# A change to a kernel

A Trainium2 kernel in raw Bass. Each change is traced through the code before it is run; then its result is given, and at the end why.

## The inputs

From the reference program:

~~~python
kernel_name = 'mk_xattn_seq_d4_seqx_r8_687a22'
~~~

The reference program's inputs, by name, type and shape:

~~~text
x: float32 [4, 256, 256]
ctx_2048: float32 [4, 64, 256]
mask_BxS2_ik0: int32 [4, 64]
mask_BxS2_bf1: bool [4, 64]
L0_xattn_q_w: float32 [256, 256]
L0_xattn_q_b: float32 [256]
L0_xattn_kv_w: float32 [256, 512]
L0_xattn_kv_b: float32 [512]
L0_xattn_out_w: float32 [256, 256]
L0_xattn_out_b: float32 [256]
L0_xattn_postnorm_w: float32 [256]
L0_xattn_mlp_w1: float32 [256, 1024]
L0_xattn_mlp_b1: float32 [1024]
L0_xattn_mlp_w2: float32 [1024, 256]
L0_xattn_mlp_b2: float32 [256]
L1_xattn_ln1_scale: float32 [256]
L1_xattn_ln1_offset: float32 [256]
L1_xattn_wq1: float32 [256, 2048]
L1_xattn_bq1: float32 [2048]
L1_xattn_wk1: float32 [256, 2048]
L1_xattn_bk1: float32 [2048]
L1_xattn_wv1: float32 [256, 2048]
L1_xattn_bv1: float32 [2048]
L1_xattn_wo1: float32 [2048, 256]
L1_xattn_bo1: float32 [256]
L1_xattn_bias_k1: float32 [1, 1, 16, 128]
L1_xattn_bias_v1: float32 [1, 1, 16, 128]
L1_xattn_ln2_scale: float32 [256]
L1_xattn_ln2_offset: float32 [256]
L1_xattn_wq2: float32 [256, 2048]
L1_xattn_bq2: float32 [2048]
L1_xattn_wk2: float32 [256, 2048]
L1_xattn_bk2: float32 [2048]
L1_xattn_wv2: float32 [256, 2048]
L1_xattn_bv2: float32 [2048]
L1_xattn_wo2: float32 [2048, 256]
L1_xattn_bo2: float32 [256]
L1_xattn_bias_k2: float32 [1, 1, 16, 128]
L1_xattn_bias_v2: float32 [1, 1, 16, 128]
L1_xattn_ln_mlp_scale: float32 [256]
L1_xattn_ln_mlp_offset: float32 [256]
L1_xattn_w_fc1: float32 [256, 1024]
L1_xattn_b_fc1: float32 [1024]
L1_xattn_w_fc2: float32 [1024, 256]
L1_xattn_b_fc2: float32 [256]
L2_xattn_ln1_w: float32 [256]
L2_xattn_ln1_b: float32 [256]
L2_xattn_q_w: float32 [256, 256]
L2_xattn_q_b: float32 [256]
L2_xattn_k_w: float32 [256, 256]
L2_xattn_k_b: float32 [256]
L2_xattn_v_w: float32 [256, 256]
L2_xattn_v_b: float32 [256]
L2_xattn_cproj_w: float32 [256, 256]
L2_xattn_cproj_b: float32 [256]
L2_xattn_ln2_w: float32 [256]
L2_xattn_ln2_b: float32 [256]
L2_xattn_fc_w: float32 [256, 1024]
L2_xattn_fc_b: float32 [1024]
L2_xattn_proj_w: float32 [1024, 256]
L2_xattn_proj_b: float32 [256]
L3_xattn_ln1_scale: float32 [256]
L3_xattn_ln1_offset: float32 [256]
L3_xattn_wq1: float32 [256, 2048]
L3_xattn_bq1: float32 [2048]
L3_xattn_wk1: float32 [256, 2048]
L3_xattn_bk1: float32 [2048]
L3_xattn_wv1: float32 [256, 2048]
L3_xattn_bv1: float32 [2048]
L3_xattn_wo1: float32 [2048, 256]
L3_xattn_bo1: float32 [256]
L3_xattn_bias_k1: float32 [1, 1, 16, 128]
L3_xattn_bias_v1: float32 [1, 1, 16, 128]
L3_xattn_ln2_scale: float32 [256]
L3_xattn_ln2_offset: float32 [256]
L3_xattn_wq2: float32 [256, 2048]
L3_xattn_bq2: float32 [2048]
L3_xattn_wk2: float32 [256, 2048]
L3_xattn_bk2: float32 [2048]
L3_xattn_wv2: float32 [256, 2048]
L3_xattn_bv2: float32 [2048]
L3_xattn_wo2: float32 [2048, 256]
L3_xattn_bo2: float32 [256]
L3_xattn_bias_k2: float32 [1, 1, 16, 128]
L3_xattn_bias_v2: float32 [1, 1, 16, 128]
L3_xattn_ln_mlp_scale: float32 [256]
L3_xattn_ln_mlp_offset: float32 [256]
L3_xattn_w_fc1: float32 [256, 1024]
L3_xattn_b_fc1: float32 [1024]
L3_xattn_w_fc2: float32 [1024, 256]
L3_xattn_b_fc2: float32 [256]
~~~

## The kernel

This version passes the check below. Parts that the changes do not touch are left out, as marked.

~~~python
import numpy as np
from contextlib import ExitStack
import concourse.bass as bass
from concourse import mybir
F32 = mybir.dt.float32
F32R = mybir.dt.float32r
I32 = mybir.dt.int32
U8 = mybir.dt.uint8
ACT = mybir.ActivationFunctionType
ALU = mybir.AluOpType
AX = mybir.AxisListType
P = 128
D = 256
DH = D // P
B = 4
S = 256
C = 64
TOK = B * S
# ... lines 19 to 25 left out
KEYS0 = S + C
# ... lines 27 to 32 left out
COLS = {}
# ... lines 34 to 43 left out
_col("L0_k_b", DH)
# ... lines 45 to 55 left out
NCOLS = sum(w for _, w in COLS.values())
# ... lines 57 to 73 left out
def build(nc, t):
    ctx = ExitStack()
    with ctx:
        def sb(name, shape, dt=F32):
            return ctx.enter_context(nc.sbuf_tensor(name, shape, dt))
        def sem(name):
            return ctx.enter_context(nc.semaphore(name))
# ... lines 81 to 85 left out
        cols = sb("cols", [P, NCOLS])
        brow = sb("brow", [P, len(ROWS), D])
        ident = sb("ident", [P, P])
        ones = sb("ones", [P, P])
        e16q = sb("e16q", [1, P])
        sums_of = sb("sums_of", [P, 2 * HD])
        qb0 = sb("qb0", [P, DH])
# ... lines 93 to 105 left out
        kinT = arena[:, 2048:4608].rearrange("p (d b n) -> p d b n", d=DH, b=B)
        w0 = arena[:, 4608:5632].rearrange("p (w d n) -> p w d n", w=2, d=DH)
# ... lines 108 to 110 left out
        prob0 = arena[:, 11776:11776 + 4 * 2 * KEYS0].rearrange("p (k n) -> p k n", k=4)
        x0 = arena[:, 14336:16384].rearrange("p (t n) -> p t n", t=TILES)
        HL = sb("HL", [P, DH, 2, KEYS0 + S], F32R)
        first_r = overlay("first_r", [P, 2 * 4 * KEYS0], F32R)
        late_slots = overlay("late_slots", [P, 2 * 4 * KEYS0 + 3 * VT0 * P], F32)
# ... lines 116 to 131 left out
        first_q = overlay("first_q", [P, 2 * 4 * 2 * S], F32R)
# ... lines 133 to 143 left out
        split_a = HL[:, :, :, :].rearrange("p m c n -> p (m c n)")
# ... lines 145 to 158 left out
        def pT0(n):
# ... lines 160 to 164 left out
            at = 2 * 4 * KEYS0 + (k - 5) * VT0 * P
            return late_slots[:, at:at + VT0 * P]
        mx = sb("mx", [P, 2, H])
        mx2 = sb("mx2", [P, 2, H])
        sm = sb("sm", [P, 2, H])
        rinv = sb("rinv", [P, 2, H])
        nb = sb("nb", [P, 2, 2])
        qT2 = arena[:, 4096:5120].rearrange("p (k m n) -> p k m n", k=2, m=4)
        inv2 = arena[:, 5120:5376]
        oT = sb("oT", [P, 2, DH, P])
        hid = arena[:, 0:4096].rearrange("p (k f n) -> p k f n", k=2, f=FT)
        hidL = arena_r[:, 0:4096].rearrange("p (k f n) -> p k f n", k=2, f=FT)
        hidH = arena_r[:, 5632:9728].rearrange("p (k f n) -> p k f n", k=2, f=FT)
        ps = ctx.enter_context(nc.psum_tensor("ps", [P, 8, 512], F32))
        spare_k = nc.dram_tensor("spare_k", (B, 2, 2, P, KEYS0), F32).ap()
        spare_q = nc.dram_tensor("spare_q", (B, 2, 2, P, S), F32).ap()
        in_vec = sem("in_vec")
        in_vw0 = sem("in_vw0")
# ... lines 183 to 188 stand in the diff
        in_l2 = sem("in_l2")
        in_ring = [sem(f"in_ring{i}") for i in range(RING)]
        stored = sem("stored")
        pool_set = sem("pool_set")
        consts_ready = sem("consts_ready")
        mask_ready = sem("mask_ready")
        kvd_ready = sem("kvd_ready")
        xb_ready = sem("xb_ready")
        proj_ps = sem("proj_ps")
        proj_act = sem("proj_act")
        proj_dve = sem("proj_dve")
        s0_ps = sem("s0_ps")
        nb_ready = sem("nb_ready")
        p0_ready = sem("p0_ready")
        hl_out = [sem(f"hl_out{i}") for i in range(2)]
        in_k0 = [sem(f"in_k0_{i}") for i in range(2)]
        in_q0 = [sem(f"in_q0_{i}") for i in range(2)]
        q0_set = sem("q0_set")
# ... lines 207 to 209 left out
        base_copied = sem("base_copied")
        hl_ready = sem("hl_ready")
        v0_ps = sem("v0_ps")
        v0_ready = sem("v0_ready")
# ... lines 214 to 274 left out
        def col(name, i=0, n=1):
            at = COLS[name][0] + i
            return cols[:, at:at + n]
# ... lines 278 to 283 left out
                bank, half = f // 2, f % 2
            return ps[:, bank, half * 256:(half + 1) * 256]
        TURN_M = ((7, 7), (7, 7), (4, 7), (7, 7))
        SCORES = ((0, 1), (2, 5))
        def turn_bank(l, b):
            return TURN_M[l][b] if b < 2 else 4
        JOBS = [("kc", m) for m in range(4)] + [("vc", b) for b in range(B)]
        NJ = len(JOBS)
        def step0(n):
            return n // 16, 4 * (n // 8 % 2) + n % 4, n // 4 % 2
        def base0_out(t):
            bank = 7 - t if t < 4 else 7
            return ps[:, bank, 0:S] if t % 2 else ps[:, bank, 0:KEYS0]
        def v0_out(b, j):
            if j < 2:
                return ps[:, 7 if b else 3, 256 * j:256 * j + 256]
            return ps[:, 7 if b else 2, 0:P]
        block = ctx.enter_context(nc.Block())
# ... lines 302 to 314 stand in the diff
                sp.dma_start(w1[:, :, :], t["w1"][l]).then_inc(in_w1, 16)
                sp.dma_start(w2[:, :, :], t["w2"][l]).then_inc(in_w2, 16)
            def load_keys(a):
                if a >= 2:
                    sp.wait_ge(wq_ready, (a - 1) * H)
                sp.dma_start(lnb[:, a % 2, :, 0:D], t["lnb"][a]).then_inc(in_ln, 16)
                for h in range(H):
                    n = a * H + h
                    if n >= RING:
                        sp.wait_ge(vw_ps, n - RING + 1)
                        sp.wait_ge(vpart_ready, n - RING + 1)
                    sp.dma_start(ring[:, n % RING, :], t["heads"][a, h]).then_inc(in_ring[n % RING], 16)
            def spread0(b, m):
                q = 2 * b + m
                for w, (spare, at) in enumerate(((spare_k, slice(0, KEYS0)), (spare_q, slice(KEYS0, KEYS0 + S)))):
                    sp.wait_ge(hl_ready, 2 * q + w + 1)
                    sp.dma_start(spare[b, m].rearrange("c p n -> p c n"), HL[:, m, :, at].bitcast(F32))\
                        .then_inc(hl_out[w], 16)
# ... lines 333 to 337 left out
                sp.dma_start(K0[96:97, m, :, 0:C].bitcast(F32),
                             mask0[96:97, b * C:(b + 1) * C].bitcast(F32).unsqueeze(1).broadcast_to([1, 4, C]))\
                    .then_inc(in_k0[m], 16)
                sp.wait_ge(hl_out[0], 16 * (q + 1))
                for block, part in enumerate((0, 1, 0)):
                    sp.dma_start(K0[32 * block:32 * block + 32, m, :, :].bitcast(F32),
                                 spare_k[b, m, part].rearrange("(j q) n -> q j n", j=4)).then_inc(in_k0[m], 16)
                sp.wait_ge(hl_out[1], 16 * (q + 1))
                for block, part in enumerate((0, 0, 1)):
                    for e in range(2):
                        at = 32 * block + 16 * e
                        sp.dma_start(Q0[at:at + 16, m, :, e, :].bitcast(F32),
                                     spare_q[b, m, part].rearrange("(j e q) n -> e q j n", j=4, e=2)[e])\
                            .then_inc(in_q0[m], 16)
            sp.wait_ge(q0_set, 1)
            sp.dma_start(K0[96:97, :, :, :].bitcast(F32).rearrange("p m j n -> p (m j n)"),
                         first_q[0:1, 0:2 * 4 * KEYS0].bitcast(F32)).then_inc(row_set, 16)
            sp.wait_ge(pool_set, 1)
# ... lines 356 to 362 stand in the diff
            sp.dma_start(x[:, :, :], t["x"]).then_inc(in_w0, 16)
            sp.dma_start(brow[:, :, :], t["brow"]).then_inc(in_w0, 16)
            load_mlp(0)
            for b in range(1, B):
                spread0(b, 0)
                spread0(b, 1)
            sp.wait_ge(s0_ps, TILES * PAIRS)
            load_keys(0)
            load_mlp(1)
            load_keys(1)
            sp.wait_ge(vw_ps, 2 * H)
            sp.wait_ge(vpart_ready, 2 * H)
            sp.dma_start(wp2, t["wp2"]).then_inc(in_l2, 16)
            sp.dma_start(vw2, t["vw2"]).then_inc(in_l2, 16)
            sp.wait_ge(rows_done, rows_before("M1"))
            sp.dma_start(ctxD, t["ctxD"]).then_inc(in_l2, 16)
            load_mlp(2)
            sp.wait_ge(rows_done, rows_before("M2"))
# ... lines 381 to 387 left out
        @block.gpsimd
        def _(pool):
            g = nc.gpsimd
            g.memset(ones[:, :], 1.0).then_inc(pool_set, 1)
            g.memset(V0, 0.0).then_inc(pool_set, 1)
            g.memset(ident[:, :], 0.0).then_inc(pool_set, 1)
            g.memset(e16q[:, :], 0.0).then_inc(pool_set, 1)
            g.memset(sums_of[:, :], 0.0).then_inc(pool_set, 1)
            pool.wait_ge(pool_set, 5)
            g.affine_select(out=ident[:, :], in_=ident[:, :], compare_op=ALU.not_equal, fill=1.0,
                            base=0, pattern=[[-1, P]], channel_multiplier=1).then_inc(pool_set, 1)
            g.memset(e16q[:, :].rearrange("p (q r) -> p q r", q=4)[:, :, HD:HD + 1], 1.0).then_inc(pool_set, 1)
            g.memset(lnb[:, :, 1, D:D + 1], 1.0).then_inc(pool_set, 1)
            g.memset(sums_of[0:C, 0:HD], 1.0).then_inc(pool_set, 1)
            pool.wait_ge(pool_set, 9)
            g.memset(sums_of[C:P, HD:2 * HD], 1.0).then_inc(pool_set, 1)
            pool.wait_ge(pool_set, 10)
            g.memset(neg_half[:, :], -0.5).then_inc(consts_ready, 1)
# ... lines 406 to 412 stand in the diff
                if n >= 2:
                    pool.wait_ge(kv_ps, n - 1)
                g.tensor_copy(wkH[:, k, :], ring[:, slot, 0:D]).then_inc(wk_step, 1)
                pool.wait_ge(wk_step, n + 1)
                g.tensor_tensor(ring_r[:, slot, 0:D], ring[:, slot, 0:D], wkH[:, k, :].bitcast(F32), ALU.subtract)\
                    .then_inc(wk_split, 1)
            def keys(a, heads):
                scale, shift = lnb[:, a % 2, 0, 0:D], lnb[:, a % 2, 1, 0:D]
                for h in heads:
                    n = a * H + h
                    k = n % 2
                    if h == 0:
                        pool.wait_ge(in_ln, 16 * (a + 1))
                        g.tensor_tensor(shift, shift, scale, ALU.subtract).then_inc(g_ready, 1)
                    pool.wait_ge(in_ring[n % RING], 16 * (n // RING + 1))
                    if n >= 2:
                        pool.wait_ge(wq_ready, n - 1)
                    g.tensor_tensor(u[:, k, :], ring[:, n % RING, 512:768], scale, ALU.mult).then_inc(u_ready, 1)
# ... lines 431 to 437 left out
                    else:
                        pool.wait_ge(vacc_ready, n)
                        g.tensor_tensor(vacc[:, :], vacc[:, :], vpart[:, k, :], ALU.add).then_inc(vacc_ready, 1)
            def split_weights(l, j):
                c, high = j // 2, j % 2 == 0
                part = slice(c % 2 * 512, c % 2 * 512 + 512)
                two = slice(2 * (c - 4), 2 * (c - 4) + 2)
# ... lines 445 to 453 left out
                else:
                    pool.wait_ge(w_step, 8 * l + c + 1)
                    g.tensor_tensor(wL, w, wH.bitcast(F32), ALU.subtract).then_inc(w_split, 1)
# ... lines 457 to 461 left out
            for n in range(TILES * PAIRS):
                pool.wait_ge(rinv0_ready, n + 1)
                w = prob0[:, n % 4, :].rearrange("p (e c) -> p e c", e=2)
                g.tensor_tensor(w, w, rinv[:, n % 2, 0:2].unsqueeze(2).broadcast_to([P, 2, KEYS0]), ALU.mult)\
# ... lines 466 to 476 left out
                if n == 8:
                    pool.wait_ge(ctx_step, 1)
                    g.tensor_tensor(ctxL[:, :, :], ctxT[:, 0, :, :], ctxH[:, :, :].bitcast(F32), ALU.subtract)\
# ... lines 480 to 483 left out
            def tokens(a):
                for n in range(TILES):
# ... lines 486 to 491 left out
                    g.tensor_tensor(x[:, n, :], x[:, n, :], crow[:, :], ALU.add).then_inc(xb_ready, 1)
# ... lines 493 to 503 left out
            def mlp_rows(l, name):
                for b in range(B):
# ... lines 506 to 511 left out
                    for pair in range(FT // 2):
                        two = slice(2 * pair, 2 * pair + 2)
                        pool.wait_ge(hid_ready, (l * B + b) * FT + 2 * pair + 2)
                        g.tensor_tensor(hidL[:, (b + 1) % 2, two, :], hid[:, (b + 1) % 2, two, :], hidH[:, b % 2, two, :].bitcast(F32),
                                        ALU.subtract).then_inc(hidL_ready, 1)
# ... lines 517 to 560 left out
        def _(pe):
            mm = nc.tensor.matmul
            def project():
                for n, (kind, i) in enumerate(JOBS):
# ... lines 565 to 567 left out
                    if kind == "kc":
                        for d in range(DH):
                            mm(o[:, 0:B * C], wp2[:, d, 512 + i * P:512 + (i + 1) * P], ctxT[:, 0, d, :],
                               start=(d == 0), stop=False)
                        mm(o[:, 0:B * C], e16q[:, :], mask2[:, :], start=False, stop=True).then_inc(proj_ps, 1)
                    else:
                        for d in range(DH):
                            mm(o[:, 0:D], ctxD[:, d, i, :], vw2[:, 0, d, :], start=(d == 0), stop=False)
                        mm(o[:, 0:D], ones[0:1, :], bo[:, 4, :], start=False, stop=True).then_inc(proj_ps, 1)
            def turn_m(l, b):
# ... lines 578 to 581 left out
                for d in range(DH):
                    for u in range(2):
                        at = d * 256 + u * P
                        last = nc.tensor.transpose(ps[:, turn_bank(l, b), at:at + P],
                                                   z[:, k, u, d * P:(d + 1) * P], ident[:, :])
                last.then_inc(zmT_ps, 1)
            def up(l, b, fs):
# ... lines 589 to 593 left out
                for f in fs:
                    if b >= 1 and f % 2 == 0:
                        pe.wait_ge(hid_ready, (n - 1) * FT + f + 2)
                    block = slice(f * P, (f + 1) * P)
                    o = up_slot(l, b, f)
                    for d in range(DH):
                        mm(o, w1H[:, d, block], hH[:, k, d, :], start=(d == 0), stop=False)
                        mm(o, w1H[:, d, block], hL[:, k, d, :], start=False, stop=False)
                        last = mm(o, w1L[:, d, block], hH[:, k, d, :], start=False, stop=(d == 1))
# ... lines 603 to 605 left out
            def down(l, b):
# ... lines 607 to 611 left out
                for u in range(2):
                    at = slice(u * P, (u + 1) * P)
                    for f in range(FT):
# ... lines 615 to 617 left out
                        mm(o, hidH[:, k, f, at], w2H[:, f, :], start=(f == 0), stop=False)
                        mm(o, hidH[:, k, f, at], w2L[:, f, :], start=False, stop=False)
                        last = mm(o, hidL[:, 1 - k, f, at], w2H[:, f, :], start=False, stop=(f == FT - 1))
                last.then_inc(f2_ps, 1)
            def attend0():
                N = TILES * PAIRS
                def base(t):
                    b, m, w = t // 4, t // 2 % 2, t % 2
                    if t == 1:
                        pe.wait_ge(w0_scaled, 1)
                    for d in range(DH):
                        last = mm(base0_out(t), w0[:, w, d, m * P:(m + 1) * P], kinT[:, d, b, C * w:KEYS0],
                                  start=(d == 0), stop=(d == 1))
                    last.then_inc(base_ps, 1)
                def values_of(b, j):
                    o = v0_out(b, j)
                    if j < 2:
                        for v in range(2):
                            for d in range(DH):
                                at = C * j + v * P
                                last = mm(o[:, v * P:(v + 1) * P], kinT[:, d, b, at:at + P], vw0[:, d, :, j, :],
                                          start=(d == 0), stop=(d == 1))
                    else:
                        for d in range(DH):
                            mm(o[0:C, 0:P], kinT[:, d, b, S:KEYS0], vw0[:, d, :, 0, :], start=(d == 0), stop=(d == 1))
                            last = mm(o[C:P, 0:P], kinT[:, d, b, 0:C], vw0[:, d, :, 1, :], start=(d == 0), stop=(d == 1))
                    last.then_inc(v0_ps, 1)
                def scores(n):
# ... lines 646 to 652 left out
                    if n == 1:
                        pe.wait_ge(v0_ready, 3)
                    if n >= 2:
                        pe.wait_ge(p0_ready, n - 1)
                    for e in range(2):
                        last = mm(ps[:, 2 * (n % 2) + e, 0:KEYS0], Q0[0:97, m, j, e, u * P:(u + 1) * P],
                                  K0[0:97, m, j, :], start=True, stop=True)
                    last.then_inc(s0_ps, 1)
                def turn(n):
                    pe.wait_ge(w0_pool, n + 1)
                    if n == 0:
                        pe.wait_ge(hl_ready, 4)
# ... lines 665 to 670 left out
                def values(n, chunks):
                    if chunks[0] == 0:
                        pe.wait_ge(pt0_ready, n + 4)
                        if n % 16 == 0:
                            pe.wait_ge(v0_ready, 3 * (n // 16) + 3)
                        if n % 8 == 0 and n > 0:
                            pe.wait_ge(o0_ready, n // 8)
                    for c in chunks:
                        for i in range(n, n + 4):
                            b, r, u = step0(i)
                            at = slice(32 * (r % 4), 32 * (r % 4) + 32)
                            last = mm(ps[at, 6, u * P:(u + 1) * P], V0[:, b, c, r, :], pT0(i)[:, c * P:(c + 1) * P],
                                      start=(c == 0), stop=(c == VT0 - 1))
                    if chunks[-1] == VT0 - 1:
                        last.then_inc(pv0_ps, 1)
                def output(g):
                    if g == 0:
                        pe.wait_ge(in_w0, 16 * 4)
                    pe.wait_ge(o0_ready, 2 * (g // 2 + 1))
                    bank = 6 if g == TILES - 2 else 7
                    for d in range(DH):
# ... lines 692 to 700 stand in the diff
                        base(t)
                    elif step == 2 and more:
                        pe.wait_ge(hl_ready, t + 1)
                        base(t + 1)
                    elif step == 5 and b >= 1:
                        if more:
                            pe.wait_ge(hl_ready, t + 2)
                        output(2 * (b - 1))
                    elif step == 6 and b >= 1:
                        pe.wait_ge(rows_done, 2 * (b - 1) + 1)
                        output(2 * (b - 1) + 1)
                    elif step == 8 and more:
                        if b >= 1:
                            pe.wait_ge(rows_done, 2 * b)
                        else:
                            pe.wait_ge(hl_ready, t + 2)
                        base(t + 2)
                    elif step == 10 and more:
                        pe.wait_ge(hl_ready, t + 3)
                        base(t + 3)
                    elif step == 12 and more:
                        pe.wait_ge(hl_ready, t + 4)
                        values_of(b + 1, 0)
                    elif step == 13 and more:
                        values_of(b + 1, 1)
                    elif step == 14 and more:
                        pe.wait_ge(v0_ready, 3 * (b + 1) + 2)
# ... lines 728 to 739 stand in the diff
                    if 3 <= i < N + 3:
                        turn(i - 3)
                    if i == N + 3:
                        values(N - 4, range(VT0))
                    elif i >= 7 and i % 16 in CHUNKS:
                        start, first, end = CHUNKS[i % 16]
                        values(i - (i - start) % 16 - 7, range(first, end))
                    if i < N:
                        aside(i % 16, i // 16)
                    if i == N - 1:
                        turn_m(0, 0)
                    elif i == N:
                        pe.wait_ge(p0_ready, N - 1)
                        up(0, 0, range(0, 4))
                    elif i == N + 1:
                        pe.wait_ge(p0_ready, N)
                        turn_m(0, 1)
                        up(0, 0, range(4, FT))
# ... lines 758 to 760 left out
            def heads_kv(a, h):
# ... lines 762 to 770 left out
                for d in range(DH):
                    at = slice(d * P, (d + 1) * P)
                    mm(ps[:, k, 0:B * C], wkH[:, k, at], ctxH[:, d, :], start=(d == 0), stop=False)
                    mm(ps[:, k, 0:B * C], wkH[:, k, at], ctxL[:, d, :], start=False, stop=False)
                    mm(ps[:, k, 0:B * C], ring_r[:, n % RING, at], ctxH[:, d, :], start=False, stop=(d == 1))
                for d in range(DH):
                    last = mm(ps[:, k, 256:512], w[:, 256 + d * P:256 + (d + 1) * P], ctxT[:, h % 2, d, :],
                              start=(d == 0), stop=(d == 1))
                last.then_inc(kv_ps, 1)
            def turn_z(tile, n):
                k, at = tile % 2, 256 if tile == 1 else 0
# ... lines 782 to 784 left out
                for d in range(DH):
                    last = nc.tensor.transpose(ps[:, 7, at + d * P:at + (d + 1) * P],
                                               z[:, k, 0, d * P:(d + 1) * P], ident[:, :])
                last.then_inc(zT_ps, 1)
            def keys(a, seq):
                l, i = ATTN[a]
                def products(h):
# ... lines 792 to 797 left out
                    for d in range(DH):
                        for p, (c, e) in enumerate(PASSES):
                            last = mm(ps[:, 2 + k, d * B * C:(d + 1) * B * C], wq[:, k, c, d * P:(d + 1) * P], KT[:, k, e, :],
# ... lines 801 to 808 left out
                    for g in range(2):
                        last = mm(ps[:, 4 + k, g * D:(g + 1) * D], VT[:, k, g * P:(g + 1) * P],
# ... lines 811 to 819 left out
            def tokens(a, seq):
                base = seq * TILES
                pe.wait_ge(a_act, H * (a + 1))
                def constant_row():
                    pe.wait_ge(vacc_ready, H * (a + 1))
                    mm(ps[:, 6, 0:D], ones[:, :], vacc[:, :], start=True, stop=False)
                    mm(ps[:, 6, 0:D], ones[0:1, :], bo[:, a, :], start=False, stop=True).then_inc(crow_ps, 1)
                def scores(g):
# ... lines 828 to 834 left out
                    sl = slice(2 * (b % 2), 2 * (b % 2) + 2)
                    for half in range(2):
                        cols_of = slice(4 * half, 4 * half + 4)
                        for d in range(DH):
                            last = mm(ps[:, SCORES[k][half], :], hT[:, k, d, 0:P],
# ... lines 840 to 852 left out
                def output(g):
# ... lines 854 to 859 left out
                    for c in range(PAIRS):
                        last = mm(ps[:, 6, 0:D], pT[:, k, c, :], VW[:, b, c, :], start=(c == 0), stop=(c == PAIRS - 1))
# ... lines 862 to 892 left out
            def attend2(seq):
# ... lines 894 to 899 left out
                def queries(g):
# ... lines 901 to 903 left out
                    for m in range(4):
                        for d in range(DH):
                            last = mm(ps[:, 4, m * P:(m + 1) * P], wp2[:, d, m * P:(m + 1) * P], hT[:, g % 2, d, 0:P],
                                      start=(d == 0), stop=(d == 1))
                    last.then_inc(q_ps, 1)
                def scores(g):
# ... lines 910 to 913 left out
                    for m in range(4):
                        for s in range(2):
                            at = slice(C * s, C * s + C)
                            last = mm(ps[:, s, m * P:(m + 1) * P], qT2[at, k, m, :], KC[at, m, b, :], start=True, stop=True)
# ... lines 918 to 926 left out
                def values(g):
# ... lines 928 to 931 left out
                    for s in range(2):
                        for w in range(2):
                            for m in range(4):
                                c = 4 * s + m
                                at = slice(32 * m, 32 * m + 32)
                                what = VC[:, b, c, :, :].rearrange("p e c -> p (e c)") if w == 0 else sums_of[:, :]
                                last = mm(ps[at, 2, w * D + s * P:w * D + (s + 1) * P], what, pT[:, k, c, :],
                                          start=True, stop=True)
                    last.then_inc(pv_ps, 1)
                def output(g):
# ... lines 942 to 944 left out
                    for d in range(DH):
                        last = mm(ps[:, 3, 0:D], oT[:, g % 2, d, :], vw2[:, 1, d, :], start=(d == 0), stop=(d == 1))
# ... lines 947 to 975 left out
                    if 1 <= i <= TILES:
                        values(i - 1)
                    if i == TILES + 1:
                        up(2, 0, range(4, FT))
                        output(TILES - 1)
            def mlp(l):
                base = l * B
                for i in range(1, B + 1):
                    if i == 1 and l == 2:
                        up(l, i, range(0, 6))
                        pe.wait_ge(rows_done, rows_before(f"M{l}"))
                        up(l, i, range(6, FT))
                    elif i < B:
                        up(l, i, range(FT))
                    elif l % 2 == 0:
                        pe.wait_ge(hid_ready, (base + B - 1) * FT + 4)
                        heads_kv(l, 0)
                        heads_kv(l, 1)
# ... lines 994 to 1000 stand in the diff
            tokens(0, 0)
            keys(1, 1)
            tokens(1, 1)
            mlp(1)
            attend2(2)
            mlp(2)
            keys(2, 3)
            tokens(2, 3)
            keys(3, 4)
            tokens(3, 4)
            mlp(3)
        def job_out(eng, copy, n):
            kind, i = JOBS[n]
            o = ps[:, n % 7, :]
            if kind == "kc":
                c = COLS["L2_k_b"][0] + i
                for j in range(4):
                    at = slice(32 * j, 32 * j + 32)
                    last = copy(KC[at, i, :, j % 2 * C:(j % 2 + 1) * C], o[at, 0:B * C].rearrange("p (b n) -> p b n", b=B),
                                cols[at, c:c + 1])
                return last
            ov = o[:, 0:D].rearrange("p (r e c) -> p r e c", r=PAIRS, e=2)
            copy(VC[0:C, i, :, 0, 0:HD], ov[0:C, :, 0, :], None)
            return copy(VC[C:P, i, :, 1, 0:HD], ov[C:P, :, 1, :], None)
        @block.scalar
        def _(act):
            a_ = nc.scalar.activation
            def copy(out, in_, bias):
                if bias is None:
                    return a_(out, in_, ACT.Copy)
# ... lines 1031 to 1037 stand in the diff
                act.wait_ge(base_ps, t + 1)
                if b >= 1:
                    act.wait_ge(hl_out[w], 16 * (2 * (b - 1) + m + 1))
                if t == 1:
                    act.wait_ge(w0_scaled, 2)
                a_(HL[:, m, 0, at], base0_out(t), ACT.Identity,
                   bias=qb0[:, m:m + 1] if w else col("L0_k_b", m)).then_inc(base_copied, 1)
            def values_of0(b, j):
                act.wait_ge(v0_ps, 3 * b + max(j, 1) + 1)
                o = v0_out(b, j)
                if j < 2:
                    last = a_(V0[:, b, 3 * j:3 * j + 2, :, HD * j:HD * j + HD],
                              o.rearrange("p (t r c) -> p t r c", t=2, r=PAIRS), ACT.Copy)
                else:
                    a_(V0[0:C, b, 2, :, 0:HD], o[0:C, 0:P].rearrange("p (r c) -> p r c", r=PAIRS), ACT.Copy)
                    last = a_(V0[C:P, b, 2, :, HD:2 * HD], o[C:P, 0:P].rearrange("p (r c) -> p r c", r=PAIRS), ACT.Copy)
                last.then_inc(v0_ready, 1)
            def exp0(n):
# ... lines 1056 to 1060 left out
                for e in range(2):
                    last = a_(prob0[:, n % 4, e * KEYS0:(e + 1) * KEYS0], ps[:, 2 * (n % 2) + e, 0:KEYS0], ACT.Exp,
                              bias=nb[:, n % 2, e:e + 1], scale=-1.0, accum_out=sm[:, n % 2, e:e + 1])
                last.then_inc(p0_ready, 1)
            def values0(half):
# ... lines 1066 to 1069 left out
                a_(oT0[:, b % 2, :, d, :], ps[:, 6, 0:2 * P].rearrange("p (u n) -> p u n", u=2), ACT.Identity,
                   bias=col("L0_v_b", d)).then_inc(o0_ready, 1)
# ... lines 1072 to 1075 left out
            def turned_m(l, b):
# ... lines 1077 to 1079 left out
                for dst in (hT, hH):
                    for d in range(DH):
                        last = a_(dst[:, k, d, :], ps[:, turn_bank(l, b), d * 256:(d + 1) * 256], ACT.Identity,
                                  scale=col(scale, d), bias=col(offset, d))
                last.then_inc(hm_ready, 1)
            def gelus(l, b, fs):
                n = l * B + b
                _, _, bias, gelu = MLP[l]
                for f in fs:
                    if f % 2 == 0:
                        act.wait_ge(f1_ps, n * FT + f + 2)
                    a_(hidH[:, b % 2, f, :], up_slot(l, b, f), gelu, bias=col(bias, f))
                    a_(hid[:, (b + 1) % 2, f, :], up_slot(l, b, f), gelu, bias=col(bias, f)).then_inc(hid_ready, 1)
                    if f == FT // 2 - 1 and 1 <= b < B - 1:
                        turned_m(l, b + 1)
            N = TILES * PAIRS
            for t in range(4):
                base0(t)
# ... lines 1098 to 1109 stand in the diff
                        values_of0(b + 1, 1)
                    elif step == 14:
                        values_of0(b + 1, 2)
                if i == N - 1:
                    turned_m(0, 0)
                elif i == N + 1:
                    gelus(0, 0, range(0, 4))
                    turned_m(0, 1)
                elif i == N + 2:
                    gelus(0, 0, range(4, FT))
                if i >= 12 and i % 16 in (13, 4):
                    values0((i - 12) // 8)
                elif i == N + 3:
                    values0(TILES - 1)
            def plus_one(n):
                at = 256 if n % TILES == 1 else 0
                act.wait_ge(zT_ps, n + (2 if n % TILES == 0 else 1))
                a_(hT[:, n % 2, :, 0:P], ps[:, 7, at:at + D].rearrange("p (d n) -> p d n", d=DH), ACT.Identity,
                   bias=ones[:, 0:1]).then_inc(h_ready, 1)
            def scaled(n, scale, offset, bank=7):
                k = n % 2
                act.wait_ge(zT_ps, n + 1)
                for d in range(DH):
                    last = a_(hT[:, k, d, 0:P], ps[:, bank, d * P:(d + 1) * P], ACT.Identity,
                              scale=col(scale, d), bias=col(offset, d))
# ... lines 1135 to 1140 left out
            def keys(a, seq):
# ... lines 1142 to 1144 left out
                for step in range(H + 1):
                    n = a * H + step
                    k = n % 2
                    if step < H:
# ... lines 1149 to 1157 left out
                        a_(vpart[:, k, :], ring[:, n % RING, WO:WO + D], ACT.Copy, scale=col(f"{l}_bias_v{i}", step))\
                            .then_inc(vpart_ready, 1)
                    if step >= 1:
                        n, h = n - 1, step - 1
                        k = n % 2
                        act.wait_ge(a_ps, n + 1)
                        slots = slice(0, 4, 3) if h % 2 == 0 else slice(1, 3)
# ... lines 1165 to 1169 left out
                    if step == 1:
# ... lines 1171 to 1235 left out
            tokens(1, 1)
            mlp(1)
            attend2(2)
            mlp(2)
            keys(2, 3)
            tokens(2, 3)
            keys(3, 4)
            tokens(3, 4)
            mlp(3)
        @block.vector
        def _(dve):
            v = nc.vector
            steps = [0]
            def link(ins):
                steps[0] += 1
                ins.then_inc(dve_step, 1)
                dve.wait_ge(dve_step, steps[0])
            def copy(out, in_, bias):
# ... lines 1254 to 1264 stand in the diff
            link(v.tensor_copy(mask_f[:, :], mask_i[:, :]))
# ... lines 1266 to 1280 stand in the diff
                    dve.wait_ge(p0_ready, n - 1)
                j = 2 * (n % 2)
                v.tensor_reduce(nb[:, n % 2, :], ps[:, j:j + 2, 0:KEYS0], AX.X, ALU.min).then_inc(nb_ready, 1)
            def copy0(n):
                dve.wait_ge(t0_ps, n + 1)
                if n >= 8:
                    dve.wait_ge(pv0_ps, (n - 8) // 4 + 1)
                v.tensor_copy(pT0(n), ps[:, 4:6, :].rearrange("p q n -> p (q n)")[:, 0:VT0 * P]).then_inc(pt0_ready, 1)
            def invert0(n):
                k = n % 2
                dve.wait_ge(p0_ready, n + 1)
                if n >= 2:
                    dve.wait_ge(w0_pool, n - 1)
                v.reciprocal(rinv[:, k, 0:2], sm[:, k, 0:2]).then_inc(rinv0_ready, 1)
            def rows0(g):
                dve.wait_ge(o_ps, g + 1)
                dve.wait_ge(xb_ready, g + 1)
                bank = 6 if g == TILES - 2 else 7
                v.tensor_tensor(x0[:, g, :], ps[:, bank, 256:512], x0[:, g, :], ALU.add).then_inc(rows_done, 1)
            def spread(src, k, u, rms):
                if rms:
                    link(v.tensor_tensor_reduce(sq[:, 0:D], src, src, 1.0 / D, 0.0, ALU.mult, ALU.add, mv[:, k, u, 1:2]))
# ... lines 1303 to 1305 left out
                return v.tensor_scalar(var[:, k, u:u + 1], mv[:, k, u, 1:2], 1e-6 if rms else 1e-5, None, ALU.add)
            def normalise(dst, src, k, u, rms):
                if rms:
                    return v.tensor_scalar(dst, src, rstd[:, k, u:u + 1], None, ALU.mult)
                return v.tensor_scalar(dst, src, mv[:, k, u, 0:1], rstd[:, k, u:u + 1], ALU.subtract, ALU.mult)
# ... lines 1311 to 1318 left out
                if b >= 2:
                    dve.wait_ge(zmT_ps, l * B + b - 1)
                elif l >= 1:
                    dve.wait_ge(zT_ps, (1, 2, 4)[l - 1] * TILES + TILES - 1 + b)
                dve.wait_ge(rstd_ready, norms_before(f"M{l}") + b + 1)
                for u in range(2):
                    last = normalise(z[:, k, u, :], src[:, 2 * b + u, :], k, u, rms)
                last.then_inc(zm_ready, 1)
            def mlp_split(l, b):
                dve.wait_ge(hm_ready, l * B + b + 1)
                v.tensor_tensor(hL[:, b % 2, :, :], hT[:, b % 2, :, :], hH[:, b % 2, :, :].bitcast(F32), ALU.subtract)\
                    .then_inc(hs_ready, 1)
            N = TILES * PAIRS
            for i in range(N + 3):
                step, b = i % 16, i // 16
                if step in (6, 7) and 1 <= b < B:
                    rows0(2 * (b - 1) + (0 if step == 6 else 1))
                if i < N:
# ... lines 1337 to 1343 stand in the diff
                if i == 50:
                    dve.wait_ge(rows_done, 2)
                    mlp_spread(0, 0)
                elif i == 52:
                    dve.wait_ge(rows_done, 4)
                    mlp_spread(0, 1)
                elif i in (56, 58):
                    mlp_z(0, (i - 56) // 2)
                elif i == N:
                    mlp_split(0, 0)
            def weights(a, h):
                l, i = ATTN[a]
                n = a * H + h
                k = n % 2
                dve.wait_ge(in_ring[n % RING], 16 * (n // RING + 1))
                if h == 0:
                    dve.wait_ge(g_ready, a + 1)
                link(v.tensor_tensor_reduce(sq[:, :], ring[:, n % RING, 2 * D:WO], lnb[:, a % 2, 1, :], 1.0 / D, 0.0,
                                            ALU.mult, ALU.add, rho[:, k:k + 1]))
# ... lines 1363 to 1365 left out
                link(v.tensor_scalar(wq[:, k, 0, :], u[:, k, :], rho[:, k:k + 1], None, ALU.add))
                v.scalar_tensor_tensor(wq[:, k, 1, :], u[:, k, :], rho[:, k:k + 1], wq[:, k, 0, :].bitcast(F32),
                                       ALU.add, ALU.subtract).then_inc(wq_ready, 1)
            def keys_rest(a, h):
                n = a * H + h
                dve.wait_ge(v_ready, n + 1)
                v.scalar_tensor_tensor(KT[:, n % 2, 1, :], ps[:, n % 2, 0:B * C], kvd[:, 0, n:n + 1],
                                       KT[:, n % 2, 0, :].bitcast(F32), ALU.add, ALU.subtract).then_inc(k_rest, 1)
            def mlp(l):
                base = l * B
                def add(b):
                    dve.wait_ge(f2_ps, base + b + 1)
                    dve.wait_ge(xb_ready, TILES * XB_AT[f"M{l}"] + 2 * b + 2)
                    v.tensor_tensor(x[:, 2 * b:2 * b + 2, :], ps[:, 5:7, 0:D], x[:, 2 * b:2 * b + 2, :], ALU.add)\
                        .then_inc(rows_done, 1)
                mlp_split(l, 1)
                for b in range(B):
# ... lines 1383 to 1387 left out
                    if b >= 1:
                        if b + 1 < B:
                            mlp_split(l, b + 1)
                        add(b - 1)
# ... lines 1392 to 1398 left out
                add(B - 1)
# ... lines 1400 to 1432 left out
            def tokens(a, seq):
                base = seq * TILES
                def softmax(g):
# ... lines 1436 to 1439 left out
                    part = [slice(0, H // 2), slice(H // 2, H)]
                    def of(stats, half):
                        return stats[:, k, part[half]].unsqueeze(2).broadcast_to([P, H // 2, C])
                    for half in range(2):
# ... lines 1444 to 1448 left out
                        v.scalar_tensor_tensor(pm[half], of(mx, half), 0.0, main[half], ALU.max, ALU.subtract)\
# ... lines 1450 to 1457 left out
                    v.tensor_reduce(sm[:, k, part[0]], pm[0], AX.X, ALU.add)
                    dve.wait_ge(e_ready, n + 1)
                    link(v.tensor_reduce(sm[:, k, part[1]], pm[1], AX.X, ALU.add))
                    link(v.tensor_tensor(sm[:, k, :], sm[:, k, :], prob[:, k, H * C:PN], ALU.add))
# ... lines 1462 to 1464 left out
                def add(g):
                    dve.wait_ge(o_ps, TILES + base + g + 1)
                    dve.wait_ge(xb_ready, TILES * XB_AT[f"T{a}"] + g + 1)
                    v.tensor_tensor(x[:, g, :], ps[:, 6, 0:D], x[:, g, :], ALU.add).then_inc(rows_done, 1)
                for g in range(TILES):
# ... lines 1470 to 1483 left out
                    if g >= 2:
                        add(g - 2)
                if a % 2 == 1:
                    add(TILES - 2)
                    add(TILES - 1)
                else:
                    first_tiles(a + 1, seq + 1, lambda: add(TILES - 2))
                    add(TILES - 1)
            def attend2(seq):
# ... lines 1493 to 1498 left out
                def queries(g):
                    dve.wait_ge(q_ps, g + 1)
                    v.tensor_tensor(qT2[:, g % 2, :, :], ps[:, 4, :].rearrange("p (m n) -> p m n", m=4),
                                    col("L2_q_b", 0, 4).unsqueeze(2).broadcast_to([P, 4, P]), ALU.add)\
# ... lines 1503 to 1510 left out
                for i in range(TILES + 2):
                    if i >= 2:
                        values(i - 2)
                    if i < TILES:
# ... lines 1515 to 1520 left out
                        v.tensor_tensor(pm, main, mj.unsqueeze(3).broadcast_to([P, 2, H // 2, C]), ALU.subtract)\
# ... lines 1522 to 1526 left out
                    if i >= 2:
# ... lines 1528 to 1530 left out
                        v.tensor_tensor(x[:, g, :], ps[:, 3, 0:D], x[:, g, :], ALU.add).then_inc(rows_done, 1)
# ... lines 1532 to 1573 left out
def _layout(i):
# ... lines 1575 to 1579 left out
    kinT = _halves(np.ascontiguousarray(kin.reshape(B * KEYS0, D).T)).reshape(P, DH, B, KEYS0)
# ... lines 1581 to 1583 left out
    cols = np.zeros((P, NCOLS), f)
    for name, (at, n) in COLS.items():
        if name == "zero":
            continue
        if name == "L0_k_b":
# ... lines 1589 to 1597 left out
        cols[:, at:at + n] = v
# ... lines 1599 to 1607 left out
    return {
        "ctxT": np.stack([_halves(cT), _halves(cTs)], axis=1),
        "ctxD": _halves(cD).reshape(P, DH, B, 2 * C),
        "kinT": kinT,
        "x": np.ascontiguousarray(i["x"].reshape(TILES, P, D).transpose(1, 0, 2)),
        "cols": cols,
# ... lines 1614 to 1616 left out
        "w0": np.stack([_halves(np.ascontiguousarray(kvw[:, :, 0])), _halves(i["L0_q_w"])], axis=1),
# ... lines 1618 to 1628 left out
def kernel(**inputs):
# ... lines 1630 to 1640 left out
    out = nc.dram_tensor("out_0_dram", (B, S, D), F32, kind="ExternalOutput").ap()
# ... lines 1642 to 1645 left out
~~~

## The check

Each version is built for the chip and then run in the instruction-level simulator with its race detector on. The run must end, and the outputs must be finite and agree with the reference within bounds. A version can fail by a data race, a semaphore race, a deadlock, NaN or inf, wrong values, a read of memory that it has not written, or a refusal by the build. The simulator fills memory that was never written with NaN and refuses most reads of bytes that still belong to an earlier tile. The race detector takes semaphore waits and drains, with what follows from them, as order. Queue order serves between TensorE's matmuls and transposes, except in the row-tile case below; on another engine it does not order a compute instruction's write after an earlier compute instruction's read, whatever the distance. It also counts as data races, when nothing orders them, two engines on one PSUM bank and 32-partition quadrant, reads included; two matmuls from different row tiles of one tiling mode into one bank and quadrant; and two Pool instructions in which different Q7 cores both read or both write the same 16 partitions, the cores being counted from each operand's start partition. A wait on an engine's compute instruction covers its earlier compute instructions. Most reads of SBUF or PSUM bytes last written under another tensor's name are refused, padding included.

## Change 1, to the kernel above

~~~diff
--- before.py
+++ after.py
@@ -183,6 +183,9 @@
         in_kin = sem("in_kin")
         in_w0 = sem("in_w0")
         in_base = sem("in_base")
+        in_w0q = sem("in_w0q")
+        in_cols = sem("in_cols")
+        in_kin1 = sem("in_kin1")
         in_w1 = sem("in_w1")
         in_w2 = sem("in_w2")
         in_ln = sem("in_ln")
@@ -302,13 +305,15 @@
         SEQ = (0, 1, 3, 4)
         @block.sync
         def _(sp):
-            sp.dma_start(w0, t["w0"]).then_inc(in_base, 16)
             sp.dma_start(kinT[:, :, 0, :], t["kinT"][:, :, 0, :]).then_inc(in_base, 16)
-            sp.dma_start(cols[:, :], t["cols"]).then_inc(in_vec, 16)
+            sp.dma_start(w0[:, 0, :, :], t["w0"][:, 0, :, :]).then_inc(in_base, 16)
+            sp.dma_start(w0[:, 1, :, :], t["w0"][:, 1, :, :]).then_inc(in_w0q, 16)
+            sp.dma_start(cols[:, :], t["cols"]).then_inc(in_cols, 16)
             sp.dma_start(mask_i[:, :], t["mask_i"]).then_inc(in_vec, 16)
             sp.dma_start(mask_u[:, :], t["mask_u"]).then_inc(in_vec, 16)
             sp.dma_start(bo[:, :, :], t["bo"]).then_inc(in_vec, 16)
             sp.dma_start(arena[:, 10752:11264].rearrange("p (d n) -> p d n", d=DH), t["vw0"]).then_inc(in_vw0, 16)
+            sp.dma_start(kinT[:, :, 1, :], t["kinT"][:, :, 1, :]).then_inc(in_kin1, 16)
             def load_mlp(l):
                 if l > 0:
                     sp.wait_ge(rows_done, rows_before(f"M{l - 1}") + B)
@@ -356,7 +361,7 @@
             sp.dma_start(first_q[96:97, :].bitcast(F32).rearrange("p (k n) -> p k n", n=P),
                          ones[96:97, :].unsqueeze(1).broadcast_to([1, 32, P])).then_inc(row_set, 16)
             spread0(0, 0)
-            sp.dma_start(kinT[:, :, 1:B, :], t["kinT"][:, :, 1:B, :]).then_inc(in_kin, 16)
+            sp.dma_start(kinT[:, :, 2:B, :], t["kinT"][:, :, 2:B, :]).then_inc(in_kin, 16)
             spread0(0, 1)
             sp.dma_start(ctxT[:, :, :, :], t["ctxT"]).then_inc(in_w0, 16)
             sp.dma_start(ow0, t["ow0"]).then_inc(in_w0, 16)
@@ -406,7 +411,7 @@
             pool.wait_ge(consts_ready, 1)
             def add_row(dst, n, name):
                 g.tensor_tensor(dst[:, n, :], x[:, n, :], brow[:, ROWS.index(name), :], ALU.add).then_inc(xb_ready, 1)
-            pool.wait_ge(in_vec, 64)
+            pool.wait_ge(in_vec, 48)
             def split_key(n):
                 k, slot = n % 2, n % RING
                 pool.wait_ge(in_ring[slot], 16 * (n // RING + 1))
@@ -692,9 +697,14 @@
                         last = mm(ps[:, bank, 256:512], oT0[:, g // 2 % 2, g % 2, d, :], ow0[:, d, :],
                                   start=(d == 0), stop=(d == 1))
                     last.then_inc(o_ps, 1)
+                def keep_busy(n):
+                    for i in range(n):
+                        mm(ps[:, 6, 0:P], ones[:, :], ones[:, :], start=True, stop=True)
                 def aside(step, b):
                     more = b + 1 < B
                     t = 4 * (b + 1)
+                    if step in (0, 2) and b == 0:
+                        return
                     if step == 0 and more:
                         pe.wait_ge(in_kin, 16)
                         pe.wait_ge(v0_ready, 3 * b + 3)
@@ -728,12 +738,21 @@
                         values_of(b + 1, 2)
                 CHUNKS = {3: (3, 0, 2), 4: (3, 2, 5), 7: (7, 0, 2), 9: (7, 2, 5), 11: (11, 0, 3), 12: (11, 3, 4),
                           13: (11, 4, 5), 15: (15, 0, 3), 1: (15, 3, 5)}
+                pe.wait_ge(pool_set, 1)
+                keep_busy(7)
+                pe.wait_ge(in_base, 32)
                 for t in range(4):
                     base(t)
                 pe.wait_ge(in_vw0, 16)
                 for j in range(3):
                     values_of(0, j)
+                pe.wait_ge(in_kin1, 16)
+                pe.wait_ge(hl_ready, 1)
+                base(4)
                 pe.wait_ge(consts_ready, 1)
+                pe.wait_ge(hl_ready, 5)
+                base(5)
+                keep_busy(4)
                 for i in range(N + 4):
                     if i < N:
                         scores(i)
@@ -994,7 +1013,6 @@
                     if i == 1:
                         pe.wait_ge(rows_done, rows_before(f"M{l}"))
                     down(l, i - 1)
-            pe.wait_ge(in_base, 32)
             attend0()
             mlp(0)
             keys(0, 0)
@@ -1031,7 +1049,7 @@
                 return a_(out, in_, ACT.Identity, bias=bias)
             act.wait_ge(pool_set, 1)
             a_(mx2[:, 0, 0:1], ones[:, 0:1], ACT.Exp)
-            act.wait_ge(in_vec, 64)
+            act.wait_ge(in_cols, 16)
             def base0(t):
                 m, w = t // 2 % 2, t % 2
                 b, at = t // 4, slice(KEYS0, KEYS0 + S) if w else slice(0, KEYS0)
@@ -1098,12 +1116,14 @@
             act.wait_ge(consts_ready, 1)
             for j in range(3):
                 values_of0(0, j)
+            base0(4)
+            base0(5)
             for i in range(N + 4):
                 step, b = i % 16, i // 16
                 if i < N:
                     exp0(i)
                 if b + 1 < B:
-                    if step in (0, 2, 8, 10):
+                    if step in ((0, 2, 8, 10) if b else (8, 10)):
                         base0(4 * (b + 1) + (0, 2, 8, 10).index(step))
                     elif step == 13:
                         values_of0(b + 1, 0)
@@ -1254,11 +1274,21 @@
                 if bias is None:
                     return v.tensor_copy(out, in_)
                 return v.tensor_scalar(out, in_, bias, None, ALU.add)
+            def split0(t):
+                m, w = t // 2 % 2, t % 2
+                at = slice(KEYS0, KEYS0 + S) if w else slice(0, KEYS0)
+                dve.wait_ge(base_copied, t + 1)
+                v.scalar_tensor_tensor(HL[:, m, 1, at], base0_out(t),
+                                       qb0[:, m:m + 1] if w else col("L0_k_b", m), HL[:, m, 0, at].bitcast(F32),
+                                       ALU.add, ALU.subtract).then_inc(hl_ready, 1)
             v.memset(Q0[0:96, :, :, :, :].bitcast(F32), 0.0).then_inc(q0_set, 1)
-            dve.wait_ge(in_base, 32)
+            dve.wait_ge(in_w0q, 16)
             v.tensor_scalar(w0[:, 1, :, :], w0[:, 1, :, :], -1.0 / HD, None, ALU.mult).then_inc(w0_scaled, 1)
-            dve.wait_ge(in_vec, 64)
+            dve.wait_ge(in_cols, 16)
             v.tensor_scalar(qb0[:, :], col("L0_q_b", 0, DH), -1.0 / HD, None, ALU.mult).then_inc(w0_scaled, 1)
+            split0(0)
+            split0(1)
+            dve.wait_ge(in_vec, 48)
             at_k, at_bias = COLS["L1_bk1"][0], COLS["L1_bias_k1"][0]
             v.tensor_tensor(kvd[:, :, :].rearrange("p w n -> p (w n)"), cols[:, at_k:at_k + 8 * H],
                             cols[:, at_bias:at_bias + 8 * H], ALU.subtract).then_inc(kvd_ready, 1)
@@ -1266,15 +1296,10 @@
             v.tensor_scalar(mask0[:, :], mask_f[:, :], 0.0, -MASKED, ALU.is_equal, ALU.mult)
             link(v.tensor_copy(mask2[:, :], mask_u[:, :]))
             v.tensor_scalar(mask2[:, :], mask2[:, :], 0.0, MASKED, ALU.is_equal, ALU.mult).then_inc(mask_ready, 1)
-            def split0(t):
-                m, w = t // 2 % 2, t % 2
-                at = slice(KEYS0, KEYS0 + S) if w else slice(0, KEYS0)
-                dve.wait_ge(base_copied, t + 1)
-                v.scalar_tensor_tensor(HL[:, m, 1, at], base0_out(t),
-                                       qb0[:, m:m + 1] if w else col("L0_k_b", m), HL[:, m, 0, at].bitcast(F32),
-                                       ALU.add, ALU.subtract).then_inc(hl_ready, 1)
-            for t in range(4):
-                split0(t)
+            split0(2)
+            split0(3)
+            split0(4)
+            split0(5)
             def max0(n):
                 dve.wait_ge(s0_ps, n + 1)
                 if n >= 2:
@@ -1337,7 +1362,7 @@
                     max0(i)
                 if 1 <= i <= N:
                     invert0(i - 1)
-                if step in (1, 3, 9, 11) and b + 1 < B:
+                if step in ((1, 3, 9, 11) if b else (9, 11)) and b + 1 < B:
                     split0(4 * (b + 1) + (1, 3, 9, 11).index(step))
                 if i >= 3:
                     copy0(i - 3)
~~~

### Trace

1. Hunks in order.
- H1: three new semaphores, `in_w0q`, `in_cols`, `in_kin1`.
- H2: SP now loads kinT block 0 and `w0[:, 0]` on `in_base`, `w0[:, 1]` on `in_w0q`, `cols` on `in_cols`, three tensors on `in_vec`, and kinT block 1 on `in_kin1`.
- H3: the later kinT load shrinks to `2:B`.
- H4: Pool waits `in_vec` 48 instead of 64.
- H5: PE gains `keep_busy` (bank 6, columns 0:128), and `aside` returns at steps 0 and 2 of b == 0.
- H6: PE preamble gains `keep_busy(7)`, the `in_base` wait, base(4), base(5), `keep_busy(4)`.
- H7: the old `in_base` wait goes.
- H8: ACT waits `in_cols`.
- H9: ACT runs base0(4), base0(5) early and skips them in the loop.
- H10, H11: DVE moves split0 up, splits it around the mask work, and waits `in_w0q`, `in_cols`, `in_vec` 48.
- H12: DVE's loop skips steps 1 and 3 for b == 0.

2. Load counts. `in_base` still receives two DMAs, 32 in all, and PE waits 32, so no partial fill can pass. `in_w0q`, `in_cols` and `in_kin1` get one DMA each and are awaited at 16. `in_vec` gets mask_i, mask_u and bo: 48, and Pool and DVE wait 48. The slices `w0[:, 0, :, :]` and `kinT[:, :, 1, :]` have the same shape on both sides, partitions in dim 0. The destinations `0`, `1`, `2:B` of kinT together cover all four blocks once.

3. Who lost coverage of `cols`, `bo` or the masks? ACT now waits only `in_cols`; its printed operands are `cols`, `qb0`, `ones`, and no mask or bo. DVE takes `in_cols` before `col("L0_q_b")` and split0, and `in_vec` before `mask_f`. PE reads `bo` only in constant_row and project, after `hl_ready` 4; split0(2), which helps give that count, stands after DVE's `in_vec` 48. Pool's printed operands after its wait are x, brow, lnb and ring, none of them cols. The omitted Pool lines cannot be judged.

4. First bases. PE waits `in_base` 32, then base(0) reads `w0[:, 0]` and kinT block 0, both under that semaphore. base(1) waits `w0_scaled` 1; DVE scaled `w0[:, 1]` after `in_w0q` 16, so the load precedes the scaling, and the scaling the matmul. DVE no longer waits `in_base`, and touches neither kinT nor `w0[:, 0]`.

5. Does split0(1) read `qb0` stale, now being only two DVE instructions after its write? The skill page on VectorE says its pipeline drain does not make a same-engine read after write safe. The chain is: the `qb0` write increments `w0_scaled` to 2; ACT's base0(1) has `act.wait_ge(w0_scaled, 2)`, then increments `base_copied`; split0(1) has `dve.wait_ge(base_copied, t + 1)`, value 2. That orders it. split0(0) uses `col("L0_k_b")` instead, under `in_cols`.

6. `keep_busy(7)`: the operand `ones` is the first Pool memset, whose increment is the one taking `pool_set` to 1. It is fp32, already used as a stationary operand, and output width 128 fits one bank. Nothing has touched bank 6 before; base(1) overwrites it later with a start matmul on the same engine, and `start=(d == 0)` resets the accumulation.

7. Bank 7 reuse. `base0_out(0)` is bank 7, and t >= 4 is bank 7 too. base(4) waits `hl_ready` 1, so split0(0) has read bank 7, and it in turn followed base0(0) through `base_copied` 1. base(5) waits `hl_ready` 5: split0(4) done, hence base0(4) done. Loop step 8 of b == 0 has t = 4 and waits `hl_ready` 6 before base(6), so split0(5) is done. Step 10 waits 7 before base(7); step 12 waits 8 before values_of(1, 0) in bank 7. No engine pair meets there unordered.

8. `keep_busy(4)` writes bank 6, which holds base 1. Its readers are base0(1) on ACT and split0(1) on DVE. `hl_ready` 5 was awaited just before; split0 runs in order 0 to 4, so split0(1) is complete. A later bank 6 user, values, is on PE. ACT and DVE read bank 6 again only after `pv0_ps` or `o_ps`. Closed on `pe.wait_ge(hl_ready, 5)`.

9. The early return drops two waits at step 0 of b == 0. `in_kin` covered block 1, now covered by `in_kin1`, waited before base(4); base(6), base(7) and values_of(1, j) use block 1 only. Block 2 is first read by base(8) at step 0 of b = 1, where `in_kin` 16 stands. `v0_ready` 3 protected banks 2 and 3 as well; `if n == 1: pe.wait_ge(v0_ready, 3)` remains in scores, and scores(0) uses banks 0 and 1. Steps 0 and 2 have no other branch in the `elif` chain at b == 0.

10. HL reuse. base0(4) overwrites `HL[:, 0, 0, 0:320]`, which spread0(0, 0) reads by DMA. ACT's line gives `hl_out[0]` >= 16*(0+0+1) = 16. Could the second spread fill that count? In spread0(0, 0), `sp.wait_ge(hl_out[0], 16 * (q + 1))` precedes the next spread's issue, so 16 means the first landed. base0(5): m = 0, w = 1, `hl_out[1]` 16, same argument. split0(4) and split0(5) write the c = 1 half after `base_copied` 5 and 6, so they inherit this.

11. Deadlock search over the preamble. PE base(5) needs split0(4), which needs base0(4), which needs base(4) (already issued) and `hl_out[0]` 16. SP reaches spread0(0, 0) after `q0_set`, `pool_set` and constant loads; its two spare DMAs need `hl_ready` 1 and 2, given by split0(0) and split0(1), which precede the mask work. base(4) has `in_kin1` 16, a load SP issues before any wait, and `hl_ready` 1 right before it. base0(4) follows values_of0(0, j): needs `v0_ps` 3, issued before base(4), and `consts_ready`, from Pool before its `in_vec` wait. split0(5) needs base(5), issued before scores(0). split0(2) and (3) need base0(2) and (3), free of HL waits. The SP's rest of spread0(0, 0) needs mask and row data, none of which waits on scores. No cycle appears; lines 333 to 337 are left out.

12. Loop indices. ACT at b == 0 takes (8, 10), with `.index` in the full tuple giving 2 and 3: base0(6), base0(7). DVE at 9 and 11 gives split0(6), split0(7). Middle trip i = 16: step 0, b = 1, base0(8), needing `hl_out[0]` 48, the third spread. `hl_ready` order stays 0 to 15. For b = 3 `b + 1 < B` is false, so nothing runs.

13. Early `hl_ready` 5 and 6 lets SP start spread0(1, 0) sooner. Its spare DMA reads HL after those counts, as required. Its overwrite of K0 and Q0 at m = 0 needs a wait on scores; that wait would sit in lines left out. Before the change too, `hl_ready` 5 came at i = 1, with scores 1 to 7 still reading m = 0, so hl_ready cannot be what guards it.

14. Weighing. No fault was found on the printed lines. The riskiest new access is base0(4) overwriting HL while the first spread is still reading, closed by `act.wait_ge(hl_out[w], 16 * (2 * (b - 1) + m + 1))`; next is `keep_busy(4)` in bank 6, closed by `hl_ready` 5. The remaining doubt lies in omitted waits on `in_vec` or K0. The forecast is that the version passes.

Verdict before the run: it passes the check (chance of passing: 89 in 100).

### Result

The version passed the check. It also gave the right result on a Trainium2 chip.

## Why change 1 passed

A near version failed with a data race:

~~~text
PsumBankConflict: PSUM bank conflict (core 0): PE WRITE(ps) and the earlier DVE READ(ps) both use PSUM bank 7, partitions 0-31, and nothing orders them: the earlier instruction is DVE instruction #4 and engine PE is only synchronized with DVE instructions through #3.
[cut]
~~~

From that version to this one:

~~~diff
--- before.py
+++ after.py
@@ -700,5 +700,5 @@
                 def keep_busy(n):
                     for i in range(n):
-                        mm(ps[:, 2, 0:P], ones[:, :], ones[:, :], start=True, stop=True)
+                        mm(ps[:, 6, 0:P], ones[:, :], ones[:, :], start=True, stop=True)
                 def aside(step, b):
                     more = b + 1 < B
@@ -748,5 +748,5 @@
                     values_of(0, j)
                 pe.wait_ge(in_kin1, 16)
-                pe.wait_ge(v0_ready, 1)
+                pe.wait_ge(hl_ready, 1)
                 base(4)
                 pe.wait_ge(consts_ready, 1)
~~~

The easiest break is bank 7. `base0_out(t)` gives bank 7 for t = 0 and for every t >= 4, so the base(4) moved into PE's preamble overwrites the bank that `split0(0)` reads on DVE. `pe.wait_ge(hl_ready, 1)` keeps it right: `split0(0)` makes that increment, and it started only after ACT's copy of base 0 (`base_copied` 1).

The near version had `pe.wait_ge(v0_ready, 1)` there. That increment comes from ACT's `values_of0(0, 0)`. ACT had earlier waited `w0_scaled` 2, the `qb0` write. DVE's order is memset, `w0` scaling, `qb0`, `split0(0)`, so `qb0` is #3 and `split0(0)` is #4. This matches the message: PE synchronized "through #3", and the earlier read is #4 in bank 7. The message does not name the PE instruction, but base(4) is PE's only write to bank 7 after base(0) and before its wait for `hl_ready` 5.

The rule is the check's and a skill page's: two engines on one PSUM bank and quadrant need an order. The same page reports such overlap as a hardware error on trn2; the near version's chip run is not shown.

`keep_busy(4)` in bank 6 rests on `pe.wait_ge(hl_ready, 5)`, after `split0(1)`.

The trace in hindsight. The forecast was right. Step 7 decided it: it found the bank 7 reuse and closed it with `hl_ready` 1, the very line the near version lacked.

Step 8 says bank 6 is read again "only after `pv0_ps` or `o_ps`". False: the MLP `add` reads `ps[:, 5:7, 0:D]` after `f2_ps`. The `hl_ready` 5 closure stands.

Step 13 says "scores 1 to 7 still reading" at the old i = 1. There `max0(1)` waits `s0_ps` 2 before `split0(4)`, so scores 2 to 7 remain. Its conclusion survives.

Step 3's operand lists are too short: the printed ACT lines also use `ring` and `nb`, among others, and the printed Pool lines also use `rinv`, `vacc` and `ctxT`, among others. Its conclusion survives, since no printed ACT operand is a mask or `bo`, and no printed Pool operand after the wait is `cols`, a mask or `bo`.

Steps 3, 11 and 13 left doubts on omitted lines. The pass shows that no `in_vec` cover, K0 or Q0 guard or preamble wait is missing under the check.

To carry over. When a matmul into a reused PSUM bank is moved earlier, check that its wait follows the last reader on every engine. Here a semaphore from ACT covered ACT's copy but not DVE's later read.
